# A change to a kernel

A Trainium2 kernel in raw Bass. Each change is traced through the code before it is run; then its result is given, and at the end why.

## The inputs

From the reference program:

~~~python
kernel_name = 'mk_gnn_preln_d1_gnn_r8_719f78'
~~~

The reference program's inputs, by name, type and shape:

~~~text
x: float32 [12500, 128]
src: int32 [212500]
dst: int32 [212500]
edge_attr_128: float32 [212500, 128]
edge_weight1: float32 [212500, 1]
L0_gnn_Wq: float32 [128, 128]
L0_gnn_bq: float32 [128]
L0_gnn_Wk: float32 [128, 128]
L0_gnn_bk: float32 [128]
L0_gnn_Wv: float32 [128, 128]
L0_gnn_bv: float32 [128]
L0_gnn_Wo: float32 [128, 128]
L0_gnn_bo: float32 [128]
L0_gnn_lam: float32 []
~~~

## The kernel

This version passes the check below. Parts that the changes do not touch are left out, as marked.

~~~python
# ... lines 1 to 3 stand in the diff
ALU = mybir.AluOpType
ACT = mybir.ActivationFunctionType
AX_X = mybir.AxisListType.X
F32 = mybir.dt.float32
I32 = mybir.dt.int32
BF16 = mybir.dt.bfloat16
P = 128
N, E, F = 12500, 212500, 128
H, D = 8, 16
# ... lines 13 to 19 left out
NCH = -(-E // (P * P))
T = NCH * P
EPAD = P * T
SUP = 16
NSUP = P // SUP
# ... lines 25 to 30 stand in the diff
W1 = P + 1
ROW = 3 * CH
BIG = 2.0 ** 100
NN = NT + 1
NCOL = NCH * NSUP
NQUAD = NCOL // QUAD
NGRP = NCOL * NG
# ... lines 38 to 40 left out
assert NCOL >= NN and NB * LB == NN and NB % 2 and NCOL % QUAD == 0 and SUP * H == P
def need(eng, sem, n):
    if not isinstance(n, int) or n > 0:
        eng.wait_ge(sem, n)
# ... lines 45 to 51 stand in the diff
    x_v = x.rearrange("(p t) f -> p (t f)", p=P)
    q_v = q_tab[0:NPAD, :].rearrange("(p t) f -> p (t f)", p=P)
    v_v = v_tab.rearrange("(p t) f -> p (t f)", p=P)
    out_v = out.rearrange("(p t) f -> p (t f)", p=P)
    state_u = state.rearrange("(u p r) k -> u p r k", p=P, r=SUP)
    with ExitStack() as ctx:
        def sb(name, shape, dt=F32):
            return ctx.enter_context(nc.sbuf_tensor(name, shape, dt))
        def sem(name):
            return ctx.enter_context(nc.semaphore(name))
        ident = sb("ident", [P, P])
# ... lines 63 to 69 stand in the diff
        bases = sb("bases", [1, T], I32)
        last_i = sb("last_i", [P, NT + 1], I32)
        has = sb("has", [P, NT])
        fix_i = sb("fix_i", [P, 1], I32)
# ... lines 74 to 78 left out
def node_pass(nc, env):
    ident, wk_sb, bk_col, heads, square_sb, first_f, nid, nidh = (env[k] for k in (
        "ident", "wk_sb", "bk_col", "heads", "square_sb", "first_f", "nid", "nidh"))
    bases, fix_i, whole_pen, cont_pen, pa_tab = (env[k] for k in (
        "bases", "fix_i", "whole_pen", "cont_pen", "pa_tab"))
    x_v, q_v, v_v, q_tab, dst_rows, dst_prev, dst_first, near_tab = (env[k] for k in (
        "x_v", "q_v", "v_v", "q_tab", "dst_rows", "dst_prev", "dst_first", "near_tab"))
    NLOAD = 11
    PARTS = (range(0, HALF // 2 + 1), range(HALF // 2 + 1, HALF))
    with ExitStack() as ctx:
        def sb(name, shape, dt=F32):
            return ctx.enter_context(nc.sbuf_tensor(name, shape, dt))
        def psum(name, shape):
            return ctx.enter_context(nc.psum_tensor(name, shape, F32))
        def sem(name):
            return ctx.enter_context(nc.semaphore(name))
        xs = sb("xs", [P, NT, F])
# ... lines 96 to 100 left out
        hb = sb("hb", [P, 2, HALF, F])
        hT = sb("hT", [P, 2, HALF, P])
        qs = sb("qs", [P, 2, HALF, F])
        vs = sb("vs", [P, 2, HALF, F])
        hT_ps = psum("hT_ps", [P, 2, 8, P])
        qv_ps = psum("qv_ps", [P, 8, 2 * F])
        dst_i = sb("dst_i", [P, 2, T], I32)
        dst_f = sb("dst_f", [P, T])
        prev_f = sb("prev_f", [P, T])
        same = sb("same", [P, T])
        first_i = sb("first_i", [P, T], I32)
        dist_sb = sb("dist_sb", [P, T])
        clipped = sb("clipped", [P, T])
        power = sb("power", [P, T])
# ... lines 115 to 118 left out
        wqv_sb = sb("wqv_sb", [P, 2 * F])
        bqv_sb = sb("bqv_sb", [P, 2 * F])
        zeros = sb("zeros", [P, F])
        rel = sb("rel", [P, T])
        rel2_i = sb("rel2_i", [P, T], I32)
        rel2 = power
        high_i, low_i = dst_i[:, 0, :], dst_i[:, 1, :]
        near = sb("near", [P, 5, T], BF16)
# ... lines 127 to 129 left out
        pa = sb("pa", [P, NCH, 2, W1])
        pen = pa[:, :, 0, 1:W1]
        att = pa[:, :, 1, 1:W1]
        def by_chunk(tile):
            return tile[:, :].rearrange("p (c i) -> p c i", i=P)
        consts = sem("consts")
# ... lines 136 to 162 left out
        near_out = sem("near_out")
# ... lines 164 to 166 left out
        def _(sp):
            def load(k, b):
                need(sp, stat_step, k - 1)
                sp.dma_start(xs[:, bass.ds(k * HALF, HALF), :].rearrange("p t f -> p (t f)"),
                             x_v[:, bass.ds(k * HALF * F, HALF * F)]).then_inc(x_in[b], 16)
            def store(k, b):
                sp.wait_ge(qv_copied, 2 * k + 2)
                sp.dma_start(q_v[:, bass.ds(k * HALF * F, HALF * F)], qs[:, b, :, :]).then_inc(q_out[b], 16)
                sp.dma_start(v_v[:, bass.ds(k * HALF * F, HALF * F)], vs[:, b, :, :]).then_inc(q_out[b], 16)
            load(0, 0)
            load(1, 1)
            sp.dma_start(ident[:, :], env["ident_in"]).then_inc(consts, 16)
            sp.dma_start(nid[:, :], env["iota_in"]).then_inc(consts, 16)
            sp.dma_start(wqv_sb[:, :], env["wqvT"]).then_inc(consts, 16)
            sp.dma_start(bqv_sb[:, :], env["bqv"].to_broadcast([P, 2 * F])).then_inc(consts, 16)
# ... lines 182 to 188 stand in the diff
            sp.dma_start(dst_i[:, 1, :], dst_prev).then_inc(dst_in, 16)
            sp.dma_start(first_i[:, :], dst_first[:, 0:T].to_broadcast([P, T])).then_inc(first_in, 16)
            load(2, 0)
            load(3, 1)
            sp.dma_start(bases[:, :], env["tile_first"]).then_inc(consts, 16)
# ... lines 194 to 199 left out
            for k in range(NSTEP - 6, NSTEP):
                store(k, k % 2)
            sp.wait_ge(zeros_ready, 1)
# ... lines 203 to 210 stand in the diff
            sp.dma_start(pa_tab[:, :, (A - 1) * W1:], pa[:, :, :, :].rearrange("p c k i -> p c (k i)")
                         ).then_inc(pa_out, 16)
            sp.wait_ge(near_out, 16 * 5)
            sp.wait_ge(pa_out, 16 * A)
# ... lines 215 to 217 left out
            sp.wait_ge(consts, 16 * NLOAD)
        @block.scalar
        def _(act):
            def spread(k, b):
                act.wait_ge(mv_ready, k + 1)
                nc.scalar.activation(sd[:, bass.ds(k * HALF, HALF)], mv[:, b, :, 1], ACT.Sqrt,
                                     bias=eps_sb[:, 0:1]).then_inc(sd_ready, 1)
            def norm_relu(k, b):
                act.wait_ge(nmr_ready, k + 1)
                for j in range(HALF):
                    n = bass.ds(k * HALF + j, 1)
# ... lines 229 to 231 left out
            def copy_turned(k, b):
                act.wait_ge(hT_ready, k + 1)
                need(act, qv_ready, 2 * k - 2)
                nc.scalar.copy(hT[:, b, :, :], hT_ps[:, b, 0:HALF, :]).then_inc(hT_copied, 1)
# ... lines 236 to 261 left out
        def _(pe):
            def turn(k, b):
                pe.wait_ge(h_ready, k + 1)
                need(pe, hT_copied, k - 1)
                for j in range(HALF):
                    t = nc.tensor.transpose(hT_ps[:, b, j, :], hb[:, b, j, :], ident[:, :])
                t.then_inc(hT_ready, 1)
            def project(k, b):
                pe.wait_ge(hT_copied, k + 1)
                for part, tiles in enumerate(PARTS):
                    need(pe, qv_copied, 2 * k - 1 + part)
# ... lines 273 to 275 left out
            pe.wait_ge(consts, 16 * NLOAD)
# ... lines 277 to 286 left out
        def _(pool):
            nc.gpsimd.memset(near[:, 3:5, :], 1.0).then_inc(near_ready, 1)
# ... lines 289 to 299 left out
            nc.gpsimd.tensor_copy(near[:, 2, :], rel[:, :]).then_inc(near_ready, 1)
            nc.gpsimd.tensor_tensor(rel2[:, :], rel[:, :], rel[:, :], ALU.mult).then_inc(pool_step, 1)
# ... lines 302 to 306 left out
            nc.gpsimd.tensor_copy(near[:, 0, :], high_i).then_inc(near_ready, 1)
            nc.gpsimd.tensor_copy(near[:, 1, :], low_i).then_inc(near_ready, 1)
        @block.vector
        def _(dve):
            nc.vector.memset(eps_sb[:, :], EPS).then_inc(made, 1)
            nc.vector.memset(zeros[:, :], 0.0).then_inc(zeros_ready, 1)
            def normalise(k, b):
# ... lines 314 to 317 left out
                nc.vector.scalar_tensor_tensor(out=nmr[:, n], in0=mv[:, b, :, 0], scalar=-1.0, in1=rstd[:, n],
                                               op0=ALU.mult, op1=ALU.mult).then_inc(nmr_ready, 1)
# ... lines 320 to 331 left out
            def take_qv(k, w, b):
                need(dve, q_out[b], 32 * w)
                for part, tiles in enumerate(PARTS):
                    dve.wait_ge(qv_ready, 2 * k + 1 + part)
                    j0, j1 = tiles[0], tiles[-1] + 1
                    for o, c0 in ((qs, 0), (vs, F)):
                        c = nc.vector.tensor_tensor(o[:, b, j0:j1, :], qv_ps[:, j0:j1, c0:c0 + F],
                                                    bqv_sb[:, None, c0:c0 + F].to_broadcast([P, j1 - j0, F]),
# ... lines 340 to 354 left out
            dve.wait_ge(consts, 16 * NLOAD)
            nc.vector.tensor_scalar(nidh[:, :], nid[:, 0:NCOL], 0.5, None, ALU.add)
# ... lines 357 to 362 left out
            nc.vector.tensor_scalar(pen, by_chunk(same), -1.0, BIG, ALU.add, ALU.mult).then_inc(step, 1)
            nc.vector.tensor_tensor(prev_f[:, :], dst_f[:, :], nfirst[:, 1:2].to_broadcast([P, T]), ALU.is_equal
# ... lines 365 to 369 left out
            nc.vector.tensor_scalar(nfirst[:, 2:3], nfirst[:, 0:1], float(T), -1.0, ALU.is_equal, ALU.add
# ... lines 371 to 373 left out
            nc.vector.scalar_tensor_tensor(out=whole_pen[:, :], in0=nfirst[:, 2:3], scalar=BIG, in1=cont_pen[:, :],
                                           op0=ALU.mult, op1=ALU.add).then_inc(step, 1)
# ... lines 376 to 382 left out
            nc.vector.scalar_tensor_tensor(out=at_f[:, 2:3], in0=at_f[:, 0:1], scalar=float(SUP),
                                           in1=nid[:, NCOL:NCOL + 1], op0=ALU.mult, op1=ALU.add).then_inc(step, 1)
            dve.wait_ge(step, 15)
            nc.vector.scalar_tensor_tensor(out=at_f[:, 0:1], in0=at_f[:, 1:2], scalar=float(P), in1=at_f[:, 2:3],
                                           op0=ALU.mult, op1=ALU.add).then_inc(step, 1)
# ... lines 388 to 401 left out
            nc.vector.tensor_tensor(att, by_chunk(power), by_chunk(keep), ALU.mult).then_inc(pa_ready, 1)
def edge_pass(nc, env):
    ident, wk_sb, bk_col, heads, square_sb, first_f, nid, nidh = (env[k] for k in (
        "ident", "wk_sb", "bk_col", "heads", "square_sb", "first_f", "nid", "nidh"))
    bases, last_i, has, fix_i, whole_pen, cont_pen = (env[k] for k in (
# ... lines 407 to 413 stand in the diff
        def psum(name, shape):
            return ctx.enter_context(nc.psum_tensor(name, shape, F32))
        def sem(name):
# ... lines 417 to 425 stand in the diff
        prod = sb("prod", [P, 2, A, GRP * P])
        terms = sb("terms", [P, 4, A, W1])
        sums = sb("sums", [P, 2, 3, A, W1])
        diffs = sb("diffs", [P, 2, A, P])
        shifted = sb("shifted", [P, A, P])
        held = sb("held", [P, NSUP, 3, A])
        rows = sb("rows", [P, 2, SUP, ROW])
        sign_out = sb("sign_out", [P, T], BF16)
        signs = sb("signs", [P, NCOL])
# ... lines 435 to 437 left out
        cnt = sb("cnt", [P, NN])
        last_f = sb("last_f", [P, NN])
        edge_i = sb("edge_i", [P, 4, NT], I32)
# ... lines 441 to 447 stand in the diff
        open_ = part_of(5 * P, 3, W1)
        diff, fac, scaled = (part_of(5 * P + 3 * W1 + 2 * P * k, 2, P) for k in range(3))
        carry_t = onehot[0:CH, 0, 0:3 * P].rearrange("p (k n) -> p k n", k=3)
        pens = sb("pens", [P, 2, CH])
        carry = sb("carry", [P, 3, CH])
        fix = sb("fix", [P, 3, CH])
        best = sb("best", [P, CH])
        cdiff = sb("cdiff", [P, 2, CH])
        cfac = sb("cfac", [P, 2, CH])
        part = sb("part", [P, 2, 2, CH])
# ... lines 458 to 467 stand in the diff
        pa_in = [sem(f"pa_in{q}") for q in range(QUAD)]
        q_in = [sem(f"q_in{r}") for r in range(RING)]
        window_in = [sem(f"window_in{r}") for r in range(RING)]
        squares_ready = sem("squares_ready")
# ... lines 472 to 474 left out
        qd_ready = sem("qd_ready")
        qd_copied = sem("qd_copied")
# ... lines 477 to 489 left out
        rows_ready = sem("rows_ready")
# ... lines 491 to 523 left out
        def exists(h, q, m):
            return not (isinstance(h, int) and not 0 <= NG * (QUAD * h + q) + m < NGRP)
        def slot(q, m):
            return (NG * q + m) % RING, (NG * q + m) // RING
        def scanned(h, q):
            return None if isinstance(h, int) and QUAD * h + q < 1 else QUAD * h + q - 1
        @block.sync
        def _(sp):
            def unit(h, q):
                u = QUAD * h + q
                need(sp, qs_turned, NG * (u - QUAD + 1))
# ... lines 535 to 543 stand in the diff
                for g in range(NG):
                    r, _ = slot(q, g)
                    _, base = nc.values_load_multi_w_load_instructions(
                        bases[0:1, bass.ds(u * SUP + g * GRP, GRP)], engines=(mybir.EngineType.SP,),
# ... lines 548 to 554 stand in the diff
                                 [SUP, H, (A + 1) * W1])).then_inc(pa_in[q], 16)
            over_units(sp, unit)
            for b in range(2):
                sp.wait_ge(rows_out[b], 16 * (NCOL // 2))
            sp.dma_start(ends_rows[:, :, :].rearrange("p k c -> p (k c)"), state_u[NCOL - NSUP:NCOL, P - 1, :, :]
# ... lines 560 to 562 left out
        def _(pool):
            def unit(h, q):
                u = QUAD * h + q
                pool.wait_ge(idx_in[q], 16 * (h + 1))
                for g in range(NG):
                    r, _ = slot(q, g)
                    need(pool, qs_turned, NG * u + g - RING + 1)
                    pool.sem_inc(pool_turns, 1)
                    for j in range(GRP):
                        pool.indirect_dma_start(
                            out=qsrc[:, r, j, :], out_offset=None, in_=q_tab,
                            in_offset=bass.IndirectOffsetOnAxis(
                                ap=idx_sb[:, q, g * GRP + j:g * GRP + j + 1], axis=0)
                        ).then_inc(q_in[r], 16)
            over_units(pool, unit)
            def batch(m, b):
                need(pool, rows_used, m - 1)
                nc.gpsimd.tensor_copy(tile_b[:, b, :], tile_i[:, bass.ds(m * LB, LB)]).then_inc(tiles_copied, 1)
                pool.wait_ge(tiles_copied, m + 1)
                pool.sem_inc(pool_turns, 1)
                for j in range(LB):
                    pool.indirect_dma_start(out=rows_i[:, b, j * P:(j + 1) * P], out_offset=None, in_=dst_rows,
                                            in_offset=bass.IndirectOffsetOnAxis(ap=tile_b[:, b, j:j + 1], axis=0)
                                            ).then_inc(rows_in[b], 16)
            pool.wait_ge(tiles_ready, 1)
            for b in range(2):
                pool.wait_ge(k_ready, NG * (NCOL - QUAD + 1 + b))
# ... lines 590 to 593 left out
            for b in range(2):
                pool.wait_ge(rows_out[b], 16 * (NCOL // 2))
            pool.indirect_dma_start(out=fix[:, :, :].rearrange("p k c -> p (k c)"), out_offset=None, in_=state,
                                    in_offset=bass.IndirectOffsetOnAxis(ap=fix_i[:, 0:1], axis=0)
# ... lines 598 to 600 left out
            pool.indirect_dma_start(out=state, out_offset=bass.IndirectOffsetOnAxis(ap=fix_i[:, 0:1], axis=0),
# ... lines 602 to 605 left out
        def _(pe):
            def sums_of_heads(h, q, m):
                n = NG * (QUAD * h + q) + m
                g = m % NG
                pe.wait_ge(prods_ready, n + 1)
                if g == 0:
                    need(pe, logits_copied, QUAD * h + q + m // NG)
                for j in range(GRP):
                    t = nc.tensor.matmul(lg_ps[2 * SUP * j:2 * SUP * (j + 1), 0:A * P], heads[:, g, :],
                                         prod[:, m % 2, :, j * P:(j + 1) * P], start=g == 0, stop=g == NG - 1)
                t.then_inc(heads_summed, 1)
            def squares(h, q, m):
                n = NG * (QUAD * h + q) + m
                p, g = (q + m // NG) % QUAD, m % NG
# ... lines 620 to 628 stand in the diff
                if g == 0:
                    pe.wait_ge(ea_in[p], 16 * (h + (q + m // NG) // QUAD + 1))
                need(pe, k_copied, n)
                nc.tensor.matmul(k_ps[:, :], wk_sb[:, :], ea_sb[:, p, g * GRP * P:(g + 1) * GRP * P],
                                 start=True, stop=True).then_inc(k_ready, 1)
            def pick(h, q, m):
# ... lines 635 to 645 stand in the diff
                r, w = slot(q, m)
# ... lines 647 to 662 stand in the diff
                v = scanned(h, q)
                for g in range(NG):
                    if exists(h, q, g - 1):
                        sums_of_heads(h, q, g - 1)
                    if exists(h, q, g + 2):
                        squares(h, q, g + 2)
                    if exists(h, q, g + 1):
# ... lines 670 to 678 stand in the diff
            squares(0, 0, 1)
            keys(0, 0, 0)
            pick(0, 0, 0)
# ... lines 682 to 684 left out
            turn_sums(NCOL - 2, 0, 1)
            turn_sums(NCOL - 2, 0, 2)
            for k in range(3):
                turn_sums(NCOL - 1, 1, k)
            pe.wait_ge(ends_in, 16)
            pe.wait_ge(pens_ready, 2)
# ... lines 691 to 697 stand in the diff
                t = nc.tensor.transpose(sq_ps[:, k * CH:(k + 1) * CH], carry_t[:, k, :], ident[0:CH, 0:CH])
            t.then_inc(carry_turned, 1)
        @block.scalar
        def _(act):
            def pick_mask(h, q, m):
                n = NG * (QUAD * h + q) + m
                act.wait_ge(squares_ready, n + 1)
                need(act, qd_ready, n - 1)
                nc.scalar.activation(onehot[:, m % 2, :], sq_ps[:, :], ACT.Relu, bias=1.0, scale=-1.0
                                     ).then_inc(onehot_ready, 1)
            def take_k(h, q, m):
                n = NG * (QUAD * h + q) + m
                act.wait_ge(k_ready, n + 1)
                need(act, prods_ready, n - 1)
                nc.scalar.activation(kq[:, m % 2, 0, :], k_ps[:, :], ACT.Identity, bias=bk_col[:, 0:1]
                                     ).then_inc(k_copied, 1)
# ... lines 714 to 720 stand in the diff
                                     scale=-1.0, accum_out=signs[:, bass.ds(u, 1)]).then_inc(signs_ready, 1)
            def take_logits(v):
                act.wait_ge(heads_summed, NG * (v + 1))
                need(act, sums_ready, v)
                nc.scalar.copy(terms[:, 1, :, 1:W1], lg_ps[:, 0:A * P].rearrange("p (a i) -> p a i", a=A)
                               ).then_inc(logits_copied, 1)
                need(act, held_ready, v - 1)
                nc.scalar.copy(terms[:, 1:4, :, 0], held[:, bass.ds(v % NSUP, 1), :, :].rearrange("p s k a -> p (s k) a")
                               ).then_inc(terms_ready, 1)
            def exps(v):
                act.wait_ge(diffs_ready, v + 1)
                nc.scalar.activation(terms[:, 0:3:2, :, 1:W1], diffs[:, :, :, :], ACT.Exp, scale=SCALE
                                     ).then_inc(exps_ready, 1)
            def take_rows(v, b, k):
                act.wait_ge(sums_turned, 3 * v + k + 1)
# ... lines 736 to 742 stand in the diff
                               sums[:, b, :, :, P]).then_inc(held_ready, 1)
            def store(v, b):
                act.wait_ge(rows_ready, 3 * (v + 1))
# ... lines 746 to 754 stand in the diff
                for g in range(NG):
                    if exists(h, q, g + 2):
                        pick_mask(h, q, g + 2)
# ... lines 758 to 771 stand in the diff
                        take_rows(v, 1 - q % 2, 0)
            act.wait_ge(ones_ready, 3)
            pick_mask(0, 0, 0)
            pick_mask(0, 0, 1)
            take_k(0, 0, 0)
# ... lines 777 to 785 stand in the diff
            act.wait_ge(cdiff_ready, 1)
            nc.scalar.activation(cfac[:, :, :], cdiff[:, :, :], ACT.Exp, scale=SCALE).then_inc(cfac_ready, 1)
            for b in range(2):
                act.wait_ge(rows_out[b], 16 * (NCOL // 2))
        @block.vector
        def _(dve):
# ... lines 792 to 794 left out
            def products(h, q, g):
                n = NG * (QUAD * h + q) + g
                dve.wait_ge(qs_turned, n + 1)
# ... lines 798 to 806 stand in the diff
                dve.wait_ge(terms_ready, v + 1)
                dve.wait_ge(pa_in[p], 16 * n)
                need(dve, sums_turned, 3 * (v - 1))
                need(dve, held_ready, v - 1)
                pen = pa_sb[:, p, 0:A, :]
                nc.vector.tensor_tensor_scan(sums[:, b, 0, :, :].rearrange("p a i -> p (a i)"),
# ... lines 813 to 816 left out
                nc.vector.tensor_tensor(shifted[:, :, :], sums[:, b, 0, :, 0:P],
                                        pen[:, :, 1:W1], ALU.add).then_inc(shift_ready, 1)
                nc.vector.tensor_tensor(diffs[:, 1, :, :], terms[:, 1, :, 1:W1], sums[:, b, 0, :, 1:W1], ALU.subtract)
                dve.wait_ge(shift_ready, v + 1)
                nc.vector.tensor_tensor(diffs[:, 0, :, :], shifted[:, :, :], sums[:, b, 0, :, 1:W1], ALU.subtract
                                        ).then_inc(diffs_ready, 1)
            def running_sums(v, p, b):
                dve.wait_ge(exps_ready, v + 1)
                nc.vector.tensor_tensor(terms[:, 3, :, 1:W1], terms[:, 2, :, 1:W1],
                                        pa_sb[:, p, A, 1:W1].unsqueeze(1).to_broadcast([P, A, P]), ALU.mult
                                        ).then_inc(weighted_ready, 1)
                dve.wait_ge(weighted_ready, v + 1)
                for k in (1, 2):
                    s = nc.vector.tensor_tensor_scan(sums[:, b, k, :, :].rearrange("p a i -> p (a i)"),
                                                     terms[:, 0, :, :].rearrange("p a i -> p (a i)"),
                                                     terms[:, k + 1, :, :].rearrange("p a i -> p (a i)"), 0.0,
                                                     ALU.mult, ALU.add)
                s.then_inc(sums_ready, 1)
            def find_tiles():
                dve.wait_ge(signs_ready, NN)
                nc.vector.tensor_scalar(last_f[:, :], signs[:, 0:NN], 0.5, T // 2 - 1.0, ALU.mult, ALU.add
# ... lines 838 to 842 left out
            def unit(h, q):
                v = scanned(h, q)
                if isinstance(h, int) and QUAD * h + q == NCOL - 2:
                    find_tiles()
                p, n = (q - 1) % QUAD, h + (q + QUAD - 1) // QUAD
                for g in range(NG):
                    products(h, q, g)
                    if g == 1 and v is not None:
                        running_max(v, p, n, 1 - q % 2)
                    if g == 3 and v is not None:
                        running_sums(v, p, 1 - q % 2)
            over_units(dve, unit)
            running_max(NCOL - 1, QUAD - 1, NQUAD, 1)
            running_sums(NCOL - 1, QUAD - 1, 1)
            le = prod[:, 0, :, :].rearrange("p a n -> p (a n)")[:, 0:LB * P].rearrange("p (l i) -> p l i", i=P)
            def count(m):
                b = m % 2
                dve.wait_ge(rows_in[b], 16 * LB * (m // 2 + 1))
                need(dve, rows_used, m)
                nc.vector.tensor_tensor(le, rows_i[:, b, :].rearrange("p (l i) -> p l i", i=P),
                                        nid[:, m * LB:(m + 1) * LB].unsqueeze(2).to_broadcast([P, LB, P]), ALU.is_le
                                        ).then_inc(le_ready, 1)
                dve.wait_ge(le_ready, m + 1)
                nc.vector.tensor_reduce(cnt[:, m * LB:(m + 1) * LB], le, AX_X, ALU.add).then_inc(rows_used, 1)
# ... lines 867 to 873 stand in the diff
                                             ).then_inc(join_step, 1)
                dve.wait_ge(join_step, 2)
                nc.vector.tensor_tensor(diff[:, 0, :], open_[:, 0, 0:P], ends[:, 3, :], ALU.add
                                        ).then_inc(join_step, 1)
                nc.vector.tensor_tensor(diff[:, 1, :], ends[:, 0, :], open_[:, 0, 1:W1], ALU.subtract)
                dve.wait_ge(join_step, 3)
                nc.vector.tensor_tensor(diff[:, 0, :], diff[:, 0, :], open_[:, 0, 1:W1], ALU.subtract
                                        ).then_inc(diff_ready, 1)
                dve.wait_ge(fac_ready, 1)
                for k in range(2):
                    m = nc.vector.tensor_tensor(scaled[:, k, :], ends[:, 1 + k, :], fac[:, 1, :], ALU.mult)
                m.then_inc(join_step, 1)
                dve.wait_ge(join_step, 4)
                for k in range(2):
                    m = nc.vector.tensor_tensor_scan(open_[:, 1 + k, 1:W1], fac[:, 0, :], scaled[:, k, :], 0.0,
                                                     ALU.mult, ALU.add)
                m.then_inc(join_step, 1)
                dve.wait_ge(join_step, 5)
                nc.vector.tensor_tensor(carry_t[:, 0, :], open_[:, 0, 0:P], ends[:, 4, :], ALU.add
# ... lines 893 to 896 left out
                nc.vector.tensor_copy(carry[:, :, :], sq_ps[:, 0:ROW].rearrange("p (k c) -> p k c", k=3)
                                      ).then_inc(join_step, 1)
            def join_fix():
# ... lines 900 to 907 left out
                for k in range(2):
                    nc.vector.tensor_tensor(part[:, k, 0, :], carry[:, 1 + k, :], cfac[:, 0, :], ALU.mult)
                    m = nc.vector.tensor_tensor(part[:, k, 1, :], fix[:, 1 + k, :], cfac[:, 1, :], ALU.mult)
# ... lines 911 to 915 left out
            def place(m0, m1):
                n = [edge_f[:, k, m0:m1] for k in range(8)]
                e_i, low_i, row_i, four_i = (edge_i[:, k, m0:m1] for k in range(4))
                at, low, tile, row, over, four, left, sofar = n
                dve.wait_ge(step, 3)
                nc.vector.tensor_scalar(at, last_f[:, m0 + 1:m1 + 1], -1.0, 0.0, ALU.add, ALU.max
                                        ).then_inc(edge_step, 1)
                dve.wait_ge(edge_step, 1)
                nc.vector.tensor_copy(e_i, at).then_inc(edge_step, 1)
# ... lines 925 to 929 left out
                nc.vector.tensor_tensor(tile, at, low, ALU.subtract).then_inc(edge_step, 1)
                dve.wait_ge(edge_step, 5)
                nc.vector.tensor_scalar(row, tile, 1.0 / (P * NCH), 0.5 / NCH - 0.5, ALU.mult, ALU.add
# ... lines 933 to 938 left out
                nc.vector.scalar_tensor_tensor(out=left, in0=row, scalar=-float(T), in1=tile, op0=ALU.mult, op1=ALU.add
                                               ).then_inc(edge_step, 1)
                dve.wait_ge(edge_step, 9)
                nc.vector.tensor_scalar(over, left, float(T), None, ALU.is_ge).then_inc(edge_step, 1)
                dve.wait_ge(edge_step, 10)
                nc.vector.tensor_tensor(row, row, over, ALU.add).then_inc(edge_step, 1)
                nc.vector.scalar_tensor_tensor(out=left, in0=over, scalar=-float(T), in1=left, op0=ALU.mult,
# ... lines 946 to 949 left out
                nc.vector.tensor_scalar(four_i, row_i, SUP - 1, None, ALU.bitwise_and).then_inc(edge_step, 1)
# ... lines 951 to 963 left out
                nc.vector.tensor_copy(last_i[:, m0 + 1:m1 + 1], at).then_inc(edge_step, 1)
            nc.vector.tensor_copy(pens[:, 0, :], whole_pen[:, 0:1].to_broadcast([P, CH])).then_inc(pens_ready, 1)
            nc.vector.tensor_copy(pens[:, 1, :], cont_pen[:, 0:1].to_broadcast([P, CH])).then_inc(pens_ready, 1)
# ... lines 967 to 977 left out
            nc.vector.scalar_tensor_tensor(out=last_f[:, :], in0=tile_f[:, :], scalar=float(P), in1=cnt[:, :],
                                           op0=ALU.mult, op1=ALU.add).then_inc(step, 1)
# ... lines 980 to 982 left out
def out_pass(nc, env):
    ident, last_i, has, state, x_v, v_v, out_v = (env[k] for k in (
        "ident", "last_i", "has", "state", "x_v", "v_v", "out_v"))
    with ExitStack() as ctx:
        def sb(name, shape, dt=F32):
            return ctx.enter_context(nc.sbuf_tensor(name, shape, dt))
        def psum(name, shape):
            return ctx.enter_context(nc.psum_tensor(name, shape, F32))
# ... lines 991 to 1025 left out
        def _(sp):
            def load(w):
                for b in range(2):
                    k = 2 * w + b
                    need(sp, res_ready, k - 1)
                    sp.dma_start(xs[:, b, :, :], x_v[:, bass.ds(k * HALF * F, HALF * F)]).then_inc(in_sem[b], 16)
                    sp.dma_start(vs[:, b, :, :], v_v[:, bass.ds(k * HALF * F, HALF * F)]).then_inc(in_sem[b], 16)
            sp.dma_start(wo_sb[:, :], env["woT"]).then_inc(wo_in, 16)
            sp.dma_start(bo_sb[:, :], env["bo"].to_broadcast([P, F])).then_inc(wo_in, 16)
# ... lines 1035 to 1071 left out
        def _(act):
            def copy(k, b):
                act.wait_ge(hvT_ready, k + 1)
                nc.scalar.copy(hvT[:, b, :, :], hT_ps[:, b, 0:HALF, :]).then_inc(hvT_copied, 1)
            def store(k, b):
                act.wait_ge(res_ready, k + 1)
                act.dma_start(out_v[:, bass.ds(k * HALF * F, HALF * F)], res[:, b, :, :]).then_inc(res_out[b], 16)
# ... lines 1079 to 1081 left out
            with act.Fori(1, NSTEP // 2) as w:
                copy(2 * w, 0)
                store(2 * w - 1, 1)
                copy(2 * w + 1, 1)
# ... lines 1086 to 1090 left out
        def _(dve):
            def hand_over(k, b):
                nc.vector.tensor_copy(last_b[:, b, :], last_i[:, bass.ds(k * HALF + 1, HALF)]
                                      ).then_inc(batch_ready, 1)
            def scores(k, w, b):
# ... lines 1096 to 1098 left out
                nc.vector.tensor_tensor(ratio[:, :, :], st[:, b, :, 2, :], rden[:, :, :], ALU.mult
# ... lines 1100 to 1104 left out
                nc.vector.tensor_tensor(score_m[:, :, :], score[:, :, :],
                                        has[:, bass.ds(k * HALF, HALF)].unsqueeze(2).to_broadcast([P, HALF, H]),
                                        ALU.mult).then_inc(step[3], 1)
                dve.wait_ge(step[3], k + 1)
                dve.wait_ge(in_sem[b], 32 * (w + 1))
                nc.vector.tensor_tensor(hv[:, b, :, :].rearrange("p t (h d) -> p (t h) d", h=H),
                                        vs[:, b, :, :].rearrange("p t (h d) -> p (t h) d", h=H),
                                        score_m[:, :, :].rearrange("p t h -> p (t h)").unsqueeze(2).to_broadcast(
                                            [P, HALF * H, D]),
                                        ALU.mult).then_inc(hv_ready, 1)
            def finish(k, w, b):
                dve.wait_ge(z_ready, k + 1)
                nc.vector.tensor_tensor(z[:, :, :], z_ps[:, b, 0:HALF, :],
                                        bo_sb[:, None, :].to_broadcast([P, HALF, F]), ALU.add).then_inc(z_step, 1)
                dve.wait_ge(z_step, k + 1)
                nc.vector.scalar_tensor_tensor(out=y[:, :, :], in0=z[:, :, :], scalar=SLOPE, in1=z[:, :, :],
                                               op0=ALU.mult, op1=ALU.max).then_inc(y_step, 1)
                dve.wait_ge(y_step, k + 1)
                need(dve, res_out[b], 16 * w)
# ... lines 1124 to 1144 left out
def kernel(**inputs):
    import ml_dtypes
    import numpy as np
    import concourse.bacc as bacc
    from concourse.bass_utils import run_bass_kernel_spmd
    def padded(a, rows, value):
        tail = np.full((rows - a.shape[0],) + a.shape[1:], value, a.dtype)
        return np.concatenate([a, tail])
    g = {k: np.asarray(v) for k, v in inputs.items()}
    src = padded(g["src"], EPAD, 0)
# ... lines 1155 to 1160 stand in the diff
    arrays = {
        "x": padded(g["x"], NPAD, 0),
        "idx": by_unit(src).transpose(3, 0, 4, 2, 1).reshape(NCOL, P, SUP),
        "dst_rows": dst.reshape(P * NCH, P),
        "dst_prev": before.reshape(P, T),
        "dst_first": dst[::P].reshape(1, T),
        "tile_first": by_unit(dst)[..., 0].transpose(3, 0, 2, 1).reshape(1, T),
        "ea": ea.reshape(NCH * NSUP, F, SUP * P),
        "dist": padded(g["edge_weight1"], EPAD, 1).reshape(P, T),
        "wqvT": np.concatenate([g["L0_gnn_Wq"].T, g["L0_gnn_Wv"].T], axis=1),
        "bqv": np.concatenate([g["L0_gnn_bq"], g["L0_gnn_bv"]]).reshape(1, 2 * F),
        "wkT": g["L0_gnn_Wk"].T,
        "bk": g["L0_gnn_bk"].reshape(F, 1),
        "woT": g["L0_gnn_Wo"].T,
        "bo": g["L0_gnn_bo"].reshape(1, F),
        "lam": g["L0_gnn_lam"].reshape(1, 1),
# ... lines 1177 to 1183 stand in the diff
    nc = bacc.Bacc("TRN2", target_bir_lowering=False, num_devices=1)
    feeds, args = {}, []
    for name, a in arrays.items():
        a = np.ascontiguousarray(a)
        feeds[f"in_{name}"] = a
        args.append(nc.dram_tensor(f"in_{name}", a.shape, mybir.dt.from_np(a.dtype), kind="ExternalInput").ap())
    args.append(nc.dram_tensor("out_0", (NPAD, F), F32, kind="ExternalOutput").ap())
# ... lines 1191 to 1193 left out
~~~

## The check

Each version is built for the chip and then run in the instruction-level simulator with its race detector on. The run must end, and the outputs must be finite and agree with the reference within bounds. A version can fail by a data race, a semaphore race, a deadlock, NaN or inf, wrong values, a read of memory that it has not written, or a refusal by the build. The simulator fills memory that was never written with NaN and refuses most reads of bytes that still belong to an earlier tile. The race detector takes semaphore waits and drains, with what follows from them, as order. Queue order serves between TensorE's matmuls and transposes, except in the row-tile case below; on another engine it does not order a compute instruction's write after an earlier compute instruction's read, whatever the distance. It also counts as data races, when nothing orders them, two engines on one PSUM bank and 32-partition quadrant, reads included; two matmuls from different row tiles of one tiling mode into one bank and quadrant; and two Pool instructions in which different Q7 cores both read or both write the same 16 partitions, the cores being counted from each operand's start partition. A wait on an engine's compute instruction covers its earlier compute instructions. Most reads of SBUF or PSUM bytes last written under another tensor's name are refused, padding included.

## Change 1, to the kernel above

~~~diff
--- before.py
+++ after.py
@@ -1,3 +1,4 @@
+import itertools
 from contextlib import ExitStack
 import concourse.bass as bass
 from concourse import mybir
@@ -25,6 +26,9 @@
 GRP = 4
 NG = SUP // GRP
 QUAD = 4
+SLOT = 2
+WIDE = GRP // SLOT
+KP = P // SLOT
 RING = 2 * NG
 A = 3
 CH = A * H
@@ -45,7 +49,7 @@
 def gnn_kernel(nc, x, idx, dst_rows, dst_prev, dst_first, tile_first, ea, dist, wqvT, bqv, wkT, bk, woT, bo, lam,
                ident_in, iota_in, square_in, heads_in, out):
     q_tab = nc.dram_tensor("q_tab", (NPAD + P, F), F32, kind="Internal").ap()
-    near_tab = nc.dram_tensor("near_tab", (5, EPAD), BF16, kind="Internal").ap()
+    near_tab = nc.dram_tensor("near_tab", (NSUP * SLOT, 5, WIDE * NG, T), BF16, kind="Internal").ap()
     v_tab = nc.dram_tensor("v_tab", (NPAD, F), F32, kind="Internal").ap()
     pa_tab = nc.dram_tensor("pa_tab", (P, NCH, (A + 1) * W1), F32, kind="Internal").ap()
     state = nc.dram_tensor("state", (EPAD, ROW), F32, kind="Internal").ap()
@@ -63,7 +67,7 @@
         wk_sb = sb("wk_sb", [P, F])
         bk_col = sb("bk_col", [P, 1])
         heads = sb("heads", [P, NG, 2 * SUP])
-        square_sb = sb("square_sb", [5, P], BF16)
+        square_sb = sb("square_sb", [5 * SLOT, SLOT, P], BF16)
         first_f = sb("first_f", [P, T])
         nid = sb("nid", [P, NCOL + 1])
         nidh = sb("nidh", [P, NCOL])
@@ -182,7 +186,7 @@
             sp.dma_start(wk_sb[:, :], env["wkT"]).then_inc(consts, 16)
             sp.dma_start(bk_col[:, :], env["bk"]).then_inc(consts, 16)
             sp.dma_start(heads[:, :, :].rearrange("p g m -> p (g m)"), env["heads_in"]).then_inc(consts, 16)
-            sp.dma_start(square_sb[:, :], env["square_in"]).then_inc(consts, 16)
+            sp.dma_start(square_sb[:, :, :].rearrange("k s p -> k (s p)"), env["square_in"]).then_inc(consts, 16)
             sp.dma_start(lam_sb[:, :], env["lam"].to_broadcast([P, 1])).then_inc(consts, 16)
             sp.dma_start(dist_sb[:, :], env["dist"]).then_inc(consts, 16)
             sp.dma_start(dst_i[:, 0, :], dst_rows.rearrange("(p c) i -> p (c i)", p=P)).then_inc(dst_in, 16)
@@ -203,8 +207,7 @@
             sp.dma_start(q_tab[NPAD:NPAD + P, :], zeros[:, :]).then_inc(zeros_out, 16)
             sp.wait_ge(near_ready, 4)
             for j in range(5):
-                sp.dma_start(near_tab[j:j + 1, :].rearrange("o (p t) -> (o p) t", p=P), near[:, j, :]
-                             ).then_inc(near_out, 16)
+                sp.dma_start(near_tab[:, j, :, :], near[:, j, :]).then_inc(near_out, 16)
             sp.wait_ge(pa_ready, 3)
             for a in range(A - 1):
                 sp.dma_start(pa_tab[:, :, a * W1:(a + 1) * W1], pa[:, :, 0, :]).then_inc(pa_out, 16)
@@ -407,7 +410,7 @@
         "bases", "last_i", "has", "fix_i", "whole_pen", "cont_pen"))
     q_tab, idx, ea, state, state_u, near_tab, pa_tab, dst_rows = (env[k] for k in (
         "q_tab", "idx", "ea", "state", "state_u", "near_tab", "pa_tab", "dst_rows"))
-    near_v = near_tab.rearrange("j (p t) -> j p t", p=P)
+    near_v = near_tab.rearrange("(s h) k w t -> s (h k) w t", h=SLOT)
     with ExitStack() as ctx:
         def sb(name, shape, dt=F32):
             return ctx.enter_context(nc.sbuf_tensor(name, shape, dt))
@@ -417,9 +420,9 @@
             return ctx.enter_context(nc.semaphore(name))
         ea_sb = sb("ea_sb", [P, QUAD, SUP * P])
         idx_sb = sb("idx_sb", [P, QUAD, SUP], I32)
-        near_sb = sb("near_sb", [5, QUAD, SUP * P], BF16)
+        near_sb = sb("near_sb", [5 * SLOT, QUAD, WIDE * NG, P], BF16)
         pa_sb = sb("pa_sb", [P, QUAD, A + 1, W1])
-        window = sb("window", [P, RING, GRP, F])
+        window = sb("window", [P, RING, WIDE, SLOT, F])
         onehot = sb("onehot", [P, 2, GRP * P])
         qsrc = sb("qsrc", [P, RING, GRP, F])
         kq = sb("kq", [P, 2, 2, GRP * P])
@@ -441,7 +444,7 @@
         edge_f = sb("edge_f", [P, 8, NT])
         ends_rows = sb("ends_rows", [P, 3, CH])
         rows_i = ea_sb[:, 0:2, 0:LB * P].bitcast(I32)
-        flat = window[0:CH, :, :, :].rearrange("p g j f -> p (g j f)")
+        flat = window[0:CH, :, :, :, :].rearrange("p g j s f -> p (g j s f)")
         def part_of(at, k, n):
             return flat[:, at:at + k * n].rearrange("p (k n) -> p k n", k=k)
         ends = part_of(0, 5, P)
@@ -458,10 +461,9 @@
         fixed = sb("fixed", [P, 3, CH])
         sq_ps = psum("sq_ps", [P, GRP * P])
         k_ps = psum("k_ps", [P, GRP * P])
-        qd_ps = psum("qd_ps", [P, GRP * P])
-        qs_ps = psum("qs_ps", [P, 2, GRP * P])
+        q_ps = psum("q_ps", [P, GRP, 4, P])
         lg_ps = psum("lg_ps", [P, 4 * P])
-        t_ps = psum("t_ps", [P, 2, 4 * P])
+        t_ps = psum("t_ps", [P, 4 * P])
         idx_in = [sem(f"idx_in{q}") for q in range(QUAD)]
         near_in = [sem(f"near_in{q}") for q in range(QUAD)]
         ea_in = [sem(f"ea_in{q}") for q in range(QUAD)]
@@ -535,9 +537,9 @@
                 sp.dma_start(idx_sb[:, q, :], idx[bass.ds(u, 1), :, :].rearrange("a p n -> (a p) n")
                              ).then_inc(idx_in[q], 16)
                 need(sp, squares_ready, NG * (u - QUAD + 1))
-                sp.dma_start(near_sb[:, q, :].rearrange("j (r i) -> j r i", r=SUP),
-                             near_v[:, bass.ds(u % NSUP * SUP, SUP), bass.ds(u // NSUP * P, P)]
-                             ).then_inc(near_in[q], 16)
+                sp.dma_start(near_sb[:, q, :, :],
+                             near_v[bass.ds(u % NSUP, 1), :, :, bass.ds(u // NSUP * P, P)].rearrange(
+                                 "o k w i -> (o k) w i")).then_inc(near_in[q], 16)
                 need(sp, k_ready, NG * (u - QUAD + 1))
                 sp.dma_start(ea_sb[:, q, :], ea[bass.ds(u, 1), :, :].rearrange("a p n -> (a p) n")
                              ).then_inc(ea_in[q], 16)
@@ -548,7 +550,10 @@
                         min_val=0, max_val=N, skip_runtime_bounds_check_because="dst is a node's number")
                     need(sp, qd_ready, NG * u + g - RING + 1)
                     for j in range(GRP):
-                        sp.dma_start(window[:, r, j, :], q_tab[bass.ds(base[j], P), :]).then_inc(window_in[r], 16)
+                        half, w = j // WIDE, j % WIDE
+                        sp.dma_start(window[half * KP:(half + 1) * KP, r, w, :, :],
+                                     q_tab[bass.ds(base[j], P), :].rearrange("(p s) f -> p s f", s=SLOT)
+                                     ).then_inc(window_in[r], 16)
                 need(sp, weighted_ready, u - QUAD + 1)
                 sp.dma_start(pa_sb[:, q, :, :].rearrange("p k i -> p (k i)"),
                              pa_tab[bass.ds(u % NSUP * SUP, SUP), bass.ds(u // NSUP, 1), :].to_broadcast(
@@ -620,9 +625,12 @@
                 if g == 0:
                     pe.wait_ge(near_in[p], 16 * (h + (q + m // NG) // QUAD + 1))
                 need(pe, onehot_ready, n)
-                nc.tensor.matmul(sq_ps[:, :], square_sb[:, :],
-                                 near_sb[:, p, :].rearrange("j (a g i) -> j g a i", g=NG, i=P)[:, g, :, :],
-                                 start=True, stop=True).then_inc(squares_ready, 1)
+                for s in range(SLOT):
+                    t = nc.tensor.matmul(sq_ps[:, :].rearrange("p (w s i) -> p w s i", w=WIDE, i=P)[:, :, s, :],
+                                         square_sb[:, s, :],
+                                         near_sb[:, p, :, :].rearrange("k (w g) i -> k g w i", g=NG)[:, g, :, :],
+                                         start=True, stop=True)
+                t.then_inc(squares_ready, 1)
             def keys(h, q, m):
                 n = NG * (QUAD * h + q) + m
                 p, g = (q + m // NG) % QUAD, m % NG
@@ -635,11 +643,14 @@
                 n = NG * (QUAD * h + q) + m
                 r, w = slot(q, m)
                 pe.wait_ge(window_in[r], 16 * GRP * (2 * h + w + 1))
-                need(pe, qd_copied, n)
+                need(pe, qd_copied, n - 1)
                 pe.wait_ge(onehot_ready, n + 1)
-                for j in range(GRP):
-                    t = nc.tensor.matmul(qd_ps[:, j * P:(j + 1) * P], window[:, r, j, :],
-                                         onehot[:, m % 2, j * P:(j + 1) * P], start=True, stop=True)
+                for w_, s in itertools.product(range(WIDE), range(SLOT)):
+                    for half in range(SLOT):
+                        k = slice(half * KP, (half + 1) * KP)
+                        at = (w_ * SLOT + s) * P
+                        t = nc.tensor.matmul(q_ps[:, half * WIDE + w_, m % 2, :], window[k, r, w_, s, :],
+                                             onehot[k, m % 2, at:at + P], start=s == 0, stop=s == SLOT - 1)
                 t.then_inc(qd_ready, 1)
             def turn(h, q, m):
                 n = NG * (QUAD * h + q) + m
@@ -647,16 +658,16 @@
                 need(pe, prods_ready, n - 1)
                 pe.wait_ge(q_in[r], 16 * GRP * (2 * h + w + 1))
                 for j in range(GRP):
-                    t = nc.tensor.transpose(qs_ps[:, m % 2, j * P:(j + 1) * P], qsrc[:, r, j, :], ident[:, :])
+                    t = nc.tensor.transpose(q_ps[:, j, 2 + m % 2, :], qsrc[:, r, j, :], ident[:, :])
                 t.then_inc(qs_turned, 1)
             def turn_sums(v, b, k):
                 if k == 0:
                     pe.wait_ge(max_ready, v + 1)
                 else:
                     pe.wait_ge(sums_ready, v + 1)
-                need(pe, rows_ready, 3 * v + k - 1)
+                need(pe, rows_ready, 3 * v + k)
                 for a in range(A):
-                    t = nc.tensor.transpose(t_ps[:, (b + k) % 2, a * P:(a + 1) * P], sums[:, b, k, a, 1:W1],
+                    t = nc.tensor.transpose(t_ps[:, a * P:(a + 1) * P], sums[:, b, k, a, 1:W1],
                                             ident[:, :])
                 t.then_inc(sums_turned, 1)
             def unit(h, q):
@@ -670,9 +681,8 @@
                         keys(h, q, g + 1)
                         pick(h, q, g + 1)
                         turn(h, q, g + 1)
-                    if g == 0 and v is not None and (not isinstance(v, int) or v > 0):
-                        turn_sums(v - 1, q % 2, 1)
-                        turn_sums(v - 1, q % 2, 2)
+                    if g in (0, 1) and v is not None and (not isinstance(v, int) or v > 0):
+                        turn_sums(v - 1, q % 2, 1 + g)
                     if g == 2 and v is not None:
                         turn_sums(v, 1 - q % 2, 0)
             squares(0, 0, 0)
@@ -691,7 +701,7 @@
             for k in range(3):
                 nc.tensor.transpose(k_ps[0:CH, k * P:(k + 1) * P], ends_rows[:, k, :], ident[:, :])
             for k in range(2):
-                t = nc.tensor.transpose(qd_ps[0:CH, k * P:(k + 1) * P], pens[:, k, :], ident[:, :])
+                t = nc.tensor.transpose(q_ps[0:CH, 0, k, :], pens[:, k, :], ident[:, :])
             t.then_inc(ends_turned, 1)
             pe.wait_ge(carry_ready, 3)
             for k in range(3):
@@ -714,7 +724,8 @@
             def take_qd(h, q, m):
                 n = NG * (QUAD * h + q) + m
                 act.wait_ge(qd_ready, n + 1)
-                nc.scalar.copy(kq[:, m % 2, 1, :], qd_ps[:, :]).then_inc(qd_copied, 1)
+                nc.scalar.copy(kq[:, m % 2, 1, :].rearrange("p (j i) -> p j i", j=GRP), q_ps[:, :, m % 2, :]
+                               ).then_inc(qd_copied, 1)
             def count_tiles(u):
                 need(act, signs_ready, u)
                 nc.scalar.activation(sign_out[:, :], first_f[:, :], ACT.Sign, bias=nidh[:, bass.ds(u, 1)],
@@ -736,7 +747,7 @@
                 if k == 0:
                     need(act, rows_out[b], 16 * (v // 2))
                 nc.scalar.copy(rows[:, b, :, k * CH:(k + 1) * CH].rearrange("p r (a h) -> p a r h", a=A),
-                               t_ps[:, (b + k) % 2, 0:A * P].rearrange("p (a r h) -> p a r h", a=A, h=H)
+                               t_ps[:, 0:A * P].rearrange("p (a r h) -> p a r h", a=A, h=H)
                                ).then_inc(rows_ready, 1)
             def hold(v, b):
                 nc.scalar.copy(held[:, bass.ds(v % NSUP, 1), :, :].rearrange("p s k a -> p (s k) a"),
@@ -746,9 +757,8 @@
                 act.dma_start(state_u[bass.ds(v, 1), :, :, :].rearrange("u p r k -> (u p) (r k)"),
                               rows[:, b, :, :].rearrange("p r k -> p (r k)")).then_inc(rows_out[b], 16)
             def finish_unit(v, b):
-                take_rows(v, b, 1)
+                take_rows(v, b, 2)
                 hold(v, b)
-                take_rows(v, b, 2)
                 store(v, b)
             def unit(h, q):
                 v = scanned(h, q)
@@ -758,14 +768,15 @@
                     if exists(h, q, g + 1):
                         take_k(h, q, g + 1)
                         take_qd(h, q, g + 1)
+                    done = v is not None and (not isinstance(v, int) or v > 0)
                     if g == 0 and v is not None:
                         take_logits(v)
                     if g == 1:
-                        if v is not None and (not isinstance(v, int) or v > 0):
-                            finish_unit(v - 1, q % 2)
-                        else:
-                            pass
+                        if done:
+                            take_rows(v - 1, q % 2, 1)
                         count_tiles(QUAD * h + q)
+                    if g == 2 and done:
+                        finish_unit(v - 1, q % 2)
                     if g == 2 and v is not None:
                         exps(v)
                     if g == 3 and v is not None:
@@ -777,9 +788,11 @@
             take_qd(0, 0, 0)
             over_units(act, unit)
             take_logits(NCOL - 1)
+            take_rows(NCOL - 2, 0, 1)
             finish_unit(NCOL - 2, 0)
             exps(NCOL - 1)
             take_rows(NCOL - 1, 1, 0)
+            take_rows(NCOL - 1, 1, 1)
             finish_unit(NCOL - 1, 1)
             act.wait_ge(diff_ready, 1)
             nc.scalar.activation(fac, diff, ACT.Exp, scale=SCALE).then_inc(fac_ready, 1)
@@ -798,9 +811,9 @@
                 dve.wait_ge(k_copied, n + 1)
                 dve.wait_ge(qd_copied, n + 1)
                 need(dve, heads_summed, n - 1)
-                nc.vector.tensor_tensor(prod[:, g % 2, 0:2, :],
-                                        qs_ps[:, g % 2, :].unsqueeze(1).to_broadcast([P, 2, GRP * P]),
-                                        kq[:, g % 2, :, :], ALU.mult)
+                nc.vector.tensor_tensor(prod[:, g % 2, 0:2, :].rearrange("p a (j i) -> p a j i", j=GRP),
+                                        q_ps[:, :, 2 + g % 2, :].unsqueeze(1).to_broadcast([P, 2, GRP, P]),
+                                        kq[:, g % 2, :, :].rearrange("p a (j i) -> p a j i", j=GRP), ALU.mult)
                 nc.vector.tensor_tensor(prod[:, g % 2, 2, :], kq[:, g % 2, 0, :], kq[:, g % 2, 1, :], ALU.mult
                                         ).then_inc(prods_ready, 1)
             def running_max(v, p, n, b):
@@ -867,7 +880,7 @@
             def join_ends():
                 dve.wait_ge(ends_turned, 1)
                 nc.vector.tensor_copy(ends[:, 0:3, :], k_ps[0:CH, 0:3 * P].rearrange("p (k n) -> p k n", k=3))
-                nc.vector.tensor_copy(ends[:, 3:5, :], qd_ps[0:CH, 0:2 * P].rearrange("p (k n) -> p k n", k=2)
+                nc.vector.tensor_copy(ends[:, 3:5, :], q_ps[0:CH, 0, 0:2, :]
                                       ).then_inc(join_step, 1)
                 dve.wait_ge(join_step, 1)
                 nc.vector.tensor_tensor_scan(open_[:, 0, 1:W1], ends[:, 3, :], ends[:, 0, :], -BIG, ALU.add, ALU.max
@@ -1155,6 +1168,12 @@
     dst = padded(g["dst"], EPAD, N)
     before = np.concatenate([np.full(1, -1, dst.dtype), dst[:-1]])
     one, at = np.ones(P, np.int64), np.arange(P)
+    def squares_of(p):
+        blocks = np.zeros((SLOT, 5, SLOT, SLOT, KP), np.int64)
+        for half, s in itertools.product(range(SLOT), range(SLOT)):
+            n = SLOT * p + s
+            blocks[half, :, s, half, :] = [one[:KP], one[:KP], -2 * n, n * n // 256 * 256, n * n % 256]
+        return blocks.reshape(5 * SLOT, SLOT * P).astype(ml_dtypes.bfloat16)
     def by_unit(a):
         return a.reshape((NSUP, GRP, NG, NCH, P) + a.shape[1:])
     ea = by_unit(padded(g["edge_attr_128"], EPAD, 0)).transpose(3, 0, 5, 2, 1, 4)
@@ -1177,7 +1196,7 @@
         "ident": np.eye(P, dtype=np.float32),
         "iota": np.concatenate([np.arange(P)[:, None] * NT + np.arange(-1, NCOL - 1)[None, :],
                                 (at // SUP * P * SUP + at % SUP)[:, None]], axis=1).astype(np.float32),
-        "square": np.stack([one, one, -2 * one * at, at * at // 256 * 256, at * at % 256]).astype(ml_dtypes.bfloat16),
+        "square": squares_of(at[:KP]),
         "heads": (at[:, None, None] // D + H * np.arange(NG)[None, :, None] == np.arange(2 * SUP)).astype(
             np.float32).reshape(P, NG * 2 * SUP),
     }
~~~

### Trace

1. Hunks in order.
- Constants: SLOT = 2, WIDE = 2, KP = 64.
- `near_tab` becomes (16, 5, 8, T); `square_sb` becomes [10, 2, 128]; their DMAs follow.
- `near_v` is "s (h k) w t"; `near_sb` is [10, 4, 8, 128]; `window` is [P, 8, 2, 2, F], same bytes; `flat` follows.
- PSUM: `qd_ps` and `qs_ps` merge into `q_ps` [P, 4, 4, P]; `t_ps` loses its second buffer.
- SP: new `near_sb` load; `window` loads go to 64-partition halves.
- PE: `squares` is two matmuls; `pick` is eight K = 64 matmuls, waits `qd_copied >= n - 1`; `turn` writes `q_ps[:, j, 2 + m % 2, :]`; `turn_sums` waits `rows_ready >= 3v + k`, k = 1, 2 issued at g = 0, 1; the `pens` transposes go to `q_ps[0:CH, 0, k, :]`.
- ACT: `take_qd` reads `q_ps[:, :, m % 2, :]`; `take_rows` calls move.
- DVE: `products` and `join_ends` read `q_ps`.
- Host: `squares_of`.

2. PSUM space. A bank is 2 KiB per partition. `sq_ps` 1, `k_ps` 1, `q_ps` 4·4·128·4 B = 8192 B = 4 banks, `lg_ps` 1, `t_ps` 1. Total 8 banks, 16384 B, exactly the limit and equal to the earlier 1+1+1+2+1+2. Every tensor is a whole number of banks, so `q_ps[:, j, :, :]` is one bank: slots 0, 1 hold qd, slots 2, 3 hold qs. `pick`/`turn` on PE, `take_qd` on ACT and `products` on DVE each touch all four banks on all 128 partitions.

3. SBUF. `near_sb` shrinks per partition from 16 KiB to 8 KiB, `square_sb` grows by 256 B. No sum is needed.

4. Near layout. `near[:, j, :]` has 128 partitions; `near_tab[:, j, :, :]` is 16 × 8 rows of T, so p = (s·2 + h)·8 + w'. Unit s covers p = 16s + 8h + w'. With "k (w g) i", w' = 4w + g, so p − 16s = (2h + w)·4 + g. The earlier "(a g i)" gave a·4 + g, thus a = 2h + w. In SP, `half, w = j // WIDE, j % WIDE` gives j = 2·half + w, and `pick` writes bank `half * WIDE + w_`. The three agree. All five `j` are stored, `near_out` still counts 16·5, so each byte loaded was written.

5. Squares. `blocks[half, :, s, half, :]` puts the coefficients for node n = 2p + s on rows 5·half..5·half+4 and columns 64·half + p, zero elsewhere. Output partition 64·half + p, column (w, s, i) holds (rel − n)² for tile 2·half + w. The window row at partition 64·half + p, slot s is `q_tab[base + 2p + s]` by "(p s) f". `at = (w_ * SLOT + s) * P` matches "(w s i)". Both matmuls use `start=True` in the one `sq_ps` bank; the Trainium skill, "PSUM — Partial Sum Buffer", states that the flag clears bits and not data, and nothing accumulates here. Values hold. `window_in[r]` still gets four increments of 16.

6. Accumulation and row tiles in `pick`. Issue order: (w0,s0,h0)→bank 0 start, (w0,s0,h1)→bank 2 start, (w0,s1,h0)→bank 0, (w0,s1,h1)→bank 2, then banks 1 and 3 for w1. No other start falls between a group's two matmuls in its bank. Row tile 0 (partitions 0–63) uses banks 0, 1 and row tile 64 uses banks 2, 3, so the two tiles of this mode never share a bank. Operand starts 0 and 64 match for `window[k, ...]` and `onehot[k, ...]`. This suspicion closes.

7. Question: can PE write a `q_ps` bank while ACT reads it for `take_qd`? First trip, n = 0. PE issues `pick(0, 0, 0)`, whose last matmul does `then_inc(qd_ready, 1)`. ACT's `take_qd(0, 0, 0)` does `act.wait_ge(qd_ready, n + 1)` = 1 and reads `q_ps[:, :, 0, :]` in all four banks. PE goes on to `turn` for n = 0 (in the loop printed directly after `pick`; the prologue line is left out). Its waits are `need(pe, prods_ready, n - 1)`, skipped at −1, and `q_in[r]`, a DMA semaphore from Pool. It writes `q_ps[:, j, 2, :]`, j = 0..3: the same four banks, all quadrants. Neither wait follows from `qd_copied`. Before the change these were `qd_ps` and `qs_ps`, separate banks. Now TensorE write and ScalarE read share bank × quadrant unordered; that page states that disjoint columns of one bank and quadrant still collide. This is a data race under the check's rule.

8. The same in the printed loop, n = 1 (g = 0, m = 1). `pick` has `need(pe, qd_copied, 0)`, skipped; `onehot_ready >= 2` comes from `pick_mask(0, 0, 1)`, which ACT issues before `take_qd(0, 0, 0)`. `keys` for n = 1 waits `k_copied >= 1`, from `take_k(0, 0, 0)`, also earlier than `take_qd`. So `pick` n = 1 writes slot 1 of banks 0–3 unordered against ACT's read of slot 0. Middle trip, n = 200: `turn` waits `prods_ready >= 199`, which implies `qd_copied >= 199` only, while `take_qd` of n = 200 is the 201st copy. Last group, n = NGRP − 1 = 104·4 − 1 = 415: `turn` waits `prods_ready >= 414`, with the same gap. The fault repeats on every group.

9. DVE against the others. `products` n reads `q_ps[:, :, 2 + g % 2, :]` after `qs_turned`, `k_copied`, `qd_copied >= n + 1`. `pick` n+1 waits `qd_copied >= n`; `keys` n+1 waits `k_copied >= n + 1`, and `take_k` n waited only `prods_ready >= n - 1`. Nothing makes PE wait for `products` n before `pick` n+1 and `turn` n+1 (`prods_ready >= n`, counting only products up to n−1). A second bank conflict, PE write with DVE read. ACT's `take_qd` n+1 and DVE's read for n are likewise unordered, reads being counted.

10. `t_ps` single buffer. `turn_sums(v, b, k)` waits `rows_ready >= 3v + k`, which is every earlier `take_rows`; `take_rows` waits `sums_turned >= 3v + k + 1`. They alternate strictly. Order on PE in unit u = 2 (v = 1): (0,1) at g = 0, (0,2) at g = 1, (1,0) at g = 2; ACT: (0,1) at g = 1, (0,2) at g = 2, (1,0) at g = 3. Indices 1, 2, 3 on both sides.

11. Deadlock? PE's (0,2) needs ACT's (0,1) at g = 1, which follows `pick_mask(g+2 = 3)`, `take_k(2)`, `take_qd(2)`. PE issues `squares(3)`, `keys(2)`, `pick(2)` at its own g = 1 before `turn_sums`. PE's (1,0) at g = 2 needs ACT's `finish_unit` at g = 2, which follows `take_qd(3)`, fed by PE's `pick(3)` earlier in g = 2. No cycle. In the tail ACT takes (102,1), (102,2), (103,0..2) with `exps(103)` before (103,0); PE's order matches, and (103,1) needs `sums_ready >= 104`, which needs only that `exps`.

12. Tail transposes into `q_ps[0:CH, 0, k, :]` follow `turn_sums(103, 1, 2)`, which waited `sums_ready >= 104`, a DVE instruction after the last `products`, itself after the last `qd_copied`. `join_ends` waits `ends_turned`. Ordered.

13. Weighing. Space fits, layouts and values agree, no wait cycle appears. The strided matmul output in `squares` stays in one bank; a refusal by the build is possible but no printed rule demands it. The missing order on the `q_ps` banks is certain on every schedule and arises in the first groups of `edge_pass`: PE's `turn` and next `pick` against ACT's `take_qd`, then against DVE's `products`. The forecast is a data race by PSUM bank conflict.

Verdict before the run: it fails with a data race (chance of passing: 3 in 100).

### Result

The version failed with a data race.

~~~text
PsumBankConflict: PSUM bank conflict (core 0): Activation READ(q_ps) and the earlier PE WRITE(q_ps) both use PSUM bank 2, partitions 0-31, and nothing orders them: the earlier instruction is PE instruction #210 and engine Activation is only synchronized with PE instructions through #209.
Prior Instruction I-3848 :  PE Matmult wait:S[q_in0]>=64 out=[dt.float32@q_ps_set+256:[[2048, 128], [1, 128]]] in=[dt.float32@ident_set:[[128, 128], [1, 128]], dt.float32@qsrc_set:[[4096, 128], [1, 128]]] start_tensor_calc=True stop_tensor_calc=True is_transpose=True tile_size=(128, 128) tile_position=(0, 0) 
Current Instruction I-5469 : ACT TensorCopy wait:S[qd_ready]>=1 out=[dt.float32@kq_set+512:[[2048, 128], [1, 512]]] in=[dt.float32@q_ps_set:[[2048, 128], [512, 4], [1, 128]]]  update:S[qd_copied]++1
~~~

## Trying a fix

Step 7 found it: PE #210 is the first transpose of `turn` for n = 0, at `q_ps` offset 256, behind `q_in0` only; the Activation read is `take_qd(0, 0, 0)`. Bank 2 follows `sq_ps` and `k_ps`. Steps 8 and 9 name the sibling conflicts.

~~~diff
--- before.py
+++ after.py
@@ -644,5 +644,5 @@
                 r, w = slot(q, m)
                 pe.wait_ge(window_in[r], 16 * GRP * (2 * h + w + 1))
-                need(pe, qd_copied, n - 1)
+                need(pe, qd_copied, n)
                 pe.wait_ge(onehot_ready, n + 1)
                 for w_, s in itertools.product(range(WIDE), range(SLOT)):
@@ -650,5 +650,5 @@
                         k = slice(half * KP, (half + 1) * KP)
                         at = (w_ * SLOT + s) * P
-                        t = nc.tensor.matmul(q_ps[:, half * WIDE + w_, m % 2, :], window[k, r, w_, s, :],
+                        t = nc.tensor.matmul(q_ps[:, half, w_, :], window[k, r, w_, s, :],
                                              onehot[k, m % 2, at:at + P], start=s == 0, stop=s == SLOT - 1)
                 t.then_inc(qd_ready, 1)
@@ -659,5 +659,5 @@
                 pe.wait_ge(q_in[r], 16 * GRP * (2 * h + w + 1))
                 for j in range(GRP):
-                    t = nc.tensor.transpose(q_ps[:, j, 2 + m % 2, :], qsrc[:, r, j, :], ident[:, :])
+                    t = nc.tensor.transpose(q_ps[:, SLOT + m % 2, j, :], qsrc[:, r, j, :], ident[:, :])
                 t.then_inc(qs_turned, 1)
             def turn_sums(v, b, k):
@@ -725,5 +725,6 @@
                 n = NG * (QUAD * h + q) + m
                 act.wait_ge(qd_ready, n + 1)
-                nc.scalar.copy(kq[:, m % 2, 1, :].rearrange("p (j i) -> p j i", j=GRP), q_ps[:, :, m % 2, :]
+                nc.scalar.copy(kq[:, m % 2, 1, :].rearrange("p (h w i) -> p h w i", h=SLOT, w=WIDE),
+                               q_ps[:, 0:SLOT, 0:WIDE, :]
                                ).then_inc(qd_copied, 1)
             def count_tiles(u):
@@ -813,5 +814,5 @@
                 need(dve, heads_summed, n - 1)
                 nc.vector.tensor_tensor(prod[:, g % 2, 0:2, :].rearrange("p a (j i) -> p a j i", j=GRP),
-                                        q_ps[:, :, 2 + g % 2, :].unsqueeze(1).to_broadcast([P, 2, GRP, P]),
+                                        q_ps[:, SLOT + g % 2, :, :].unsqueeze(1).to_broadcast([P, 2, GRP, P]),
                                         kq[:, g % 2, :, :].rearrange("p a (j i) -> p a j i", j=GRP), ALU.mult)
                 nc.vector.tensor_tensor(prod[:, g % 2, 2, :], kq[:, g % 2, 0, :], kq[:, g % 2, 1, :], ALU.mult
~~~

Banks 0 and 1 of `q_ps` now hold qd by row tile, guarded by `qd_copied >= n`; banks 2 and 3 hold qs by parity, guarded by `prods_ready >= n - 1`. The total stays at eight banks, and the row tiles stay apart. The stricter wait asks only for `take_qd` of the preceding group, so no cycle appears. The main risk is a hidden fault in the other rewritten parts. Chance of passing: 85 in 100.

The patched version passed the check.

The run confirms that the patch clears the reported conflict and that no other fault shows; it was not run on a chip. By the code, the regrouped banks remove the reported pair, `turn` against `take_qd` of the same group, and the wait `need(pe, qd_copied, n)` orders the next `pick` after `take_qd`. The patch cures the fault. It gives up the second buffer for qd: `pick` of a group now waits for `take_qd` of the one before, and slots 2 and 3 of banks 0 and 1 of `q_ps` stay unused. No run tested either part alone.

## Why change 1 failed

The Trainium skill, "PSUM — Partial Sum Buffer", gives the rule behind the check: two engines that access one bank and quadrant at the same time collide even on disjoint columns, so such accesses must be ordered. Before the change, `qd_ps` had a bank of its own and `qs_ps` one bank per parity, with `need(pe, qd_copied, n)` in `pick` and `need(pe, prods_ready, n - 1)` in `turn`.

On a chip, overlapping accesses would raise `PSUM_COLLISION` (status 1004) and give wrong reads, by that page; not run.

The trace in hindsight. Step 7 decided it, on the bank layout of step 2. It rested on the left-out prologue call of `turn`; the message confirms that call. Step 6's bank numbers are relative to `q_ps`, and its separation of the row tiles holds in the patched version too. The results settle step 13's doubt: the build accepted the strided output in `squares`, and the patched version passed with the layouts of steps 4 and 5 and the single `t_ps` buffer of step 10. The conflicts of steps 8 and 9 follow from the code, but no message shows them.

To carry over. When a change merges PSUM tensors or turns them into column slots of one tensor, map each slot to its 2 KiB bank and check that accesses by different engines to one bank and quadrant are ordered by waits or drains, or by what follows from them, reads against reads included. Double-buffering by columns inside a bank does not separate the accesses of two engines.
